# A change to a kernel

A Trainium2 kernel in raw Bass. Each change is traced through the code before it is run; then its result is given, and at the end why.

## The inputs

From the reference program:

~~~python
kernel_name = 'mk_conv_preact_d2_conv_nchw96_8468e6'
~~~

The reference program's inputs, by name, type and shape:

~~~text
x: float32 [4, 96, 256, 256]
L0_conv_Wq: float32 [96, 96]
L0_conv_bq: float32 [96]
L0_conv_Wk: float32 [96, 96]
L0_conv_bk: float32 [96]
L0_conv_Wv: float32 [96, 96]
L0_conv_bv: float32 [96]
L0_conv_Wp: float32 [96, 96]
L0_conv_bp: float32 [96]
L0_conv_lepe_w: float32 [96, 1, 3, 3]
L0_conv_lepe_b: float32 [96]
L1_conv_in_proj_w: float32 [192, 96]
L1_conv_conv_w: float32 [96, 1, 3, 3]
L1_conv_conv_b: float32 [96]
L1_conv_x_proj_w: float32 [2, 8, 96]
L1_conv_dt_proj_w: float32 [2, 96, 6]
L1_conv_dt_proj_b: float32 [2, 96]
L1_conv_A_logs: float32 [192, 1]
L1_conv_Ds: float32 [192]
L1_conv_out_norm_w: float32 [96]
L1_conv_out_norm_b: float32 [96]
L1_conv_out_proj_w: float32 [96, 96]
L1_conv_scale_w: float32 [1, 96, 1, 1]
~~~

## The kernel

This version passes the check below. Parts that the changes do not touch are left out, as marked.

~~~python
from contextlib import ExitStack, contextmanager
import numpy as np
import concourse.bass as bass
from concourse import mybir
F32 = mybir.dt.float32
U32 = mybir.dt.uint32
ALU = mybir.AluOpType
ACT = mybir.ActivationFunctionType
AX = mybir.AxisListType
B, C, H, W = 4, 96, 256, 256
GS = 8
P = GS * GS
GH, GW = H // GS, W // GS
NW = B * GH * GW
# ... lines 15 to 19 left out
R = 6
# ... lines 21 to 23 left out
def unit_constants():
# ... lines 25 to 36 left out
    group = np.kron(np.eye(C // 3), np.ones((3, 3))).astype(np.float32) / np.float32(3)
# ... lines 38 to 42 left out
class Core:
# ... lines 44 to 47 left out
    def sb(self, name, shape, dt=F32):
        return self.ctx.enter_context(self.nc.sbuf_tensor(name, shape, dt))
# ... lines 50 to 54 left out
    def apart(self, eng):
        eng.sem_inc(self.passed, 1)
# ... lines 57 to 63 left out
def setup_weights(core, w):
    nc, d = core.nc, core.d
    with core.stage() as k:
# ... lines 67 to 85 left out
        loads = [
# ... lines 87 to 90 left out
            (w["wd"][C:C + 1, :, :], d["dtb"]), (w["inw"][:], d["in_w_t"]), (w["wo"][:], d["wo_t"]),
# ... lines 92 to 94 left out
        with nc.Block() as block:
            @block.sync
            def _(sp):
                for to, src in loads:
                    sp.dma_start(to, src).then_inc(loaded, 16)
# ... lines 100 to 103 left out
            def _(dve):
                dve.wait_ge(loaded, 16 * len(loads))
                nc.vector.tensor_tensor(bsum[:], bvl[:, 0:1], bvl[:, 1:2], ALU.add).then_inc(summed, 1)
                nc.vector.tensor_tensor(w["dsum"][:], ds[:, 0:1], ds[:, 1:2], ALU.add)
# ... lines 108 to 117 left out
                nc.vector.tensor_tensor(crow[:], p2[0:1, 0:C], bp[:], ALU.add).then_inc(crow_ready, 1)
                dve.wait_ge(powed, 1)
                nc.vector.tensor_scalar(w["nega"][:], aexp[:], -1.0, None, ALU.mult).then_inc(stored, 1)
# ... lines 121 to 135 left out
def image_stats(core, w, stats, pooled, wconv):
# ... lines 137 to 140 left out
    with core.stage() as k:
        xin = k.sb("a_x", [C, SLOTS, RT])
        x_in = [k.sem(f"a_x_in{s}") for s in range(SLOTS)]
# ... lines 144 to 149 left out
        with nc.Block() as block:
            @block.scalar
            def _(act):
                act.sem_inc(copied, 2)
# ... lines 154 to 167 left out
            def _(pe):
                pe.sem_inc(multiplied, 2)
# ... lines 170 to 180 left out
            def _(sp):
                sp.dma_start(shifts[:], d["shifts"]).then_inc(shifts_in, 16)
                with sp.Fori(0, B) as b:
                    with sp.Fori(0, GH // SLOTS) as g:
                        for s in range(SLOTS):
                            sp.wait_ge(x_free, b * GH + g * SLOTS + (s + 1))
                            sp.dma_start(xin[:, s, :], x[:, b, g * SLOTS + s, :]).then_inc(x_in[s], 16)
            @block.vector
            def _(dve):
                dve.sem_inc(x_free, SLOTS)
                with dve.Fori(0, NT // SLOTS) as g:
                    for s in range(SLOTS):
                        dve.wait_ge(x_in[s], g * 16 + 16)
# ... lines 194 to 201 left out
def group_coefficients(core, w, name, stats, gscale, gbias):
    nc = core.nc
    with core.stage() as k:
# ... lines 205 to 210 left out
        step, grouped, rooted = k.sem(name + "step"), k.sem(name + "grouped"), k.sem(name + "rooted")
        per = NT // B * 24
        with nc.Block() as block:
            @block.vector
            def _(dve):
# ... lines 216 to 219 left out
                nc.vector.tensor_tensor(var[:], mv[:, :, 0], mv[:, :, 0], ALU.mult)
                nc.vector.tensor_copy(s2[:, 0, :], mv[:, :, 0]).then_inc(step, 1)
                dve.wait_ge(step, 2)
                nc.vector.tensor_tensor(s2[:, 1, :], var[:], mv[:, :, 1], ALU.add).then_inc(step, 1)
# ... lines 224 to 226 left out
                nc.vector.tensor_tensor(var[:], gs[:, 0, :], gs[:, 0, :], ALU.mult).then_inc(step, 1)
# ... lines 228 to 230 left out
                nc.vector.tensor_scalar(var[:], std[:], GEPS, None, ALU.add).then_inc(step, 1)
# ... lines 232 to 234 left out
                nc.vector.tensor_tensor(std[:], gscale[:], gscale[:], ALU.mult).then_inc(step, 1)
                dve.wait_ge(step, 9)
                nc.vector.scalar_tensor_tensor(mv[:, :, 0], std[:], -0.5, var[:], ALU.mult, ALU.mult).then_inc(step, 1)
                dve.wait_ge(step, 10)
                nc.vector.scalar_tensor_tensor(gscale[:], mv[:, :, 0], 1.5, gscale[:], ALU.add, ALU.mult
                                               ).then_inc(step, 1)
                dve.wait_ge(step, 11)
                nc.vector.scalar_tensor_tensor(gbias[:], gs[:, 0, :], -1.0, gscale[:], ALU.mult, ALU.mult)
# ... lines 243 to 251 left out
def top_windows(core, pooled, gscale, gbias, nbr_w, nbr_i):
    nc = core.nc
    T = NW // 128
    HALF = 1024
    with core.stage() as k:
# ... lines 257 to 266 left out
        ps = [k.ps(f"sim{i}", [128, HALF]) for i in range(4)]
        normed, own_ready, sim, copied, step, kept, exped, fin = (
            k.sem("b_" + n) for n in ("normed", "own_ready", "sim", "copied", "step", "kept", "exped", "fin"))
        Q = NW // HALF
        with nc.Block() as block:
# ... lines 272 to 280 left out
            def _(pe):
                pe.sem_inc(sim, Q)
                pe.wait_ge(normed, 1)
                with pe.Fori(0, T // 2) as i:
                    for u in range(2):
                        pe.wait_ge(own_ready, i * 2 + (u + 1))
                        for q in range(Q):
                            pe.wait_ge(copied, (i * 2 + u) * Q + q)
                            for h in range(2):
                                mm = nc.tensor.matmul(ps[q][:, h * 512:(h + 1) * 512], own[:, u, :],
                                                      pooled[:, q * HALF + h * 512:q * HALF + (h + 1) * 512],
# ... lines 292 to 294 left out
            def _(act):
                act.sem_inc(copied, Q - 1)
                act.sem_inc(kept, 2)
                with act.Fori(0, T // 2) as i:
                    for u in range(2):
                        act.wait_ge(kept, i * 2 + (u + 1))
                        for q in range(Q):
                            act.wait_ge(sim, (i * 2 + u) * Q + (q + 1 + Q))
                            nc.scalar.copy(score[:, u, q * HALF:(q + 1) * HALF], ps[q][:]).then_inc(copied, 1)
                act.wait_ge(step, 1)
                nc.scalar.activation(ex[:], diff[:], ACT.Exp).then_inc(exped, 1)
            @block.vector
            def _(dve):
                for b in range(B):
                    sl = pooled[:, b * GH * GW:(b + 1) * GH * GW]
                    last = nc.vector.tensor_scalar(sl, sl, gscale[:, b:b + 1], gbias[:, b:b + 1],
                                                   ALU.mult, ALU.add)
# ... lines 312 to 327 left out
                dve.wait_ge(exped, 1)
                nc.vector.tensor_reduce(tot[:], ex[:], AX.X, ALU.add).then_inc(step, 1)
# ... lines 330 to 332 left out
                nc.vector.tensor_tensor(nbr_w[:], ex[:], rtot[:].unsqueeze(2).to_broadcast([128, T, TOPK]), ALU.mult)
def window_convs(core, w, wconv, gscale, gbias):
# ... lines 335 to 338 left out
    Q = 8
# ... lines 340 to 344 left out
    with core.stage() as k:
# ... lines 346 to 353 left out
        x_in = [k.sem(f"l_x_in{q}") for q in range(Q)]
        part_out = [k.sem(f"l_part_out{q}") for q in range(Q)]
        xg_out = [k.sem(f"l_xg_out{s}") for s in range(NS)]
        (coef_set, xn_ready, turned, turned_dve, turned_act, conved, conved_dve, conved_act, back, back_out,
         projected, added, ones, freed) = (
            k.sem("l_" + n) for n in ("coef_set", "xn_ready", "turned", "turned_dve", "turned_act", "conved",
                                      "conved_dve", "conved_act", "back", "back_out", "projected", "added",
                                      "ones", "freed"))
# ... lines 362 to 365 left out
        with nc.Block() as block:
            @block.sync
            def _(sp):
                with sp.Fori(0, B) as b:
                    with sp.Fori(0, M) as m:
                        for q in range(Q):
                            sp.wait_ge(freed, (b * M + m) * Q + (q + 1))
                            sp.dma_start(xr[:, q, :], x[:, b, m * Q + q, :]).then_inc(x_in[q], 16)
            @block.scalar
            def _(act):
                act.sem_inc(back_out, 2)
                act.sem_inc(conved_act, 1)
                for s in range(NS):
                    act.sem_inc(xg_out[s], 16)
                with act.Fori(0, B) as b:
# ... lines 381 to 383 left out
                    with act.Fori(0, M) as m:
                        j = b * M + m
                        for q in range(Q + 1):
                            if q < Q:
                                act.wait_ge(x_in[q], j * 16 + 16)
# ... lines 389 to 405 left out
                        for g in range(TG):
                            act.wait_ge(back, j * TG + (g + 1))
                            if g == 0:
                                act.wait_ge(ones, 1)
# ... lines 410 to 413 left out
            def _(dve):
                dve.sem_inc(conved_dve, 1)
                dve.sem_inc(added, 2)
                nc.vector.memset(lc[C:C + 1, :, :], 1.0).then_inc(ones, 1)
                with dve.Fori(0, B * M) as j:
# ... lines 419 to 424 left out
                    for g in range(TG):
                        q, s = g // GPR, g % GPR
                        dve.wait_ge(projected, j * TG + (g + 1))
                        res = xr[:, q, :].rearrange("c (r n k) -> c n r k", r=GS, k=GS)[:, s * 8:(s + 1) * 8]
                        nc.vector.tensor_tensor(res, pw[g % 2][:], res, ALU.add).then_inc(added, 1)
            @block.gpsimd
            def _(pool):
                pool.sem_inc(freed, Q)
                with pool.Fori(0, B * M) as j:
                    for q in range(Q + 1):
# ... lines 435 to 438 left out
                        if q:
                            pool.wait_ge(part_out[q - 1], j * 16 + 16)
                            pool.sem_inc(freed, 1)
            @block.tensor
            def _(pe):
                def project(j, g):
                    pe.wait_ge(back_out, j * TG + (g + 3))
                    pe.wait_ge(added, j * TG + (g + 1))
                    nc.tensor.matmul(pw[g % 2][:].rearrange("c n r k -> c (n r k)"), w["wp1"][:], lc[:, g % 2, :],
                                     start=True, stop=True).then_inc(projected, 1)
                pe.wait_ge(ones, 1)
# ... lines 450 to 484 left out
def attend(core, w, stats, nbr_w, nbr_i, gscale, gbias):
    nc, d = core.nc, core.d
    UW = 16
    UT = UW * P
    N = NW // UW
    UPR = GW // UW
    SLOTS = 4
    BODY = SLOTS * UPR
# ... lines 493 to 496 left out
    assert BODY * UW == 128 and BODY == 2 * QUARTERS
# ... lines 498 to 502 left out
    with core.stage() as k:
# ... lines 504 to 509 left out
        rs = k.sb("d_rs", [128, 2, 8])
# ... lines 511 to 521 left out
        p_o = k.ps("d_p_o", [C, UW, GS, GS])
        xw_in, cx_in, pr_in, x1_out = ([k.sem(f"d_{n}{s}") for s in range(SLOTS)]
                                       for n in ("xw_in", "cx_in", "pr_in", "x1_out"))
        (ones, queries, queries_out, scores, maxed, centred, exped, softmaxed, p_ready, values, values_out,
         turned, turned_out, attended, added, x1_ready) = (
            k.sem("d_" + n) for n in ("ones", "queries", "queries_out", "scores", "maxed", "centred", "exped",
# ... lines 528 to 536 left out
        def mixes(n, i):
            return not isinstance(n, int) or 0 <= n < N - AHEAD * BODY
# ... lines 539 to 541 left out
        def units(step):
            def over(eng):
                for j in range(-2, BODY):
                    step(j, j % BODY, j // BODY, lambda m: m >= 0)
                with eng.Fori(1, T - AHEAD) as i:
                    for k in range(BODY):
                        step(i * BODY + k, k, i, lambda m: True)
                for j in range(N - AHEAD * BODY, N + 3):
                    step(j, j % BODY, j // BODY, lambda m: m < N)
            return over
        def landed(i, k):
            return (i + k // BODY) * 16 + 16
        def slot(k):
            return k % BODY // UPR
        with nc.Block() as block:
# ... lines 557 to 599 left out
            def _(pe):
                def make_queries(n, k, i):
                    if k % UPR == 0:
                        pe.wait_ge(xw_in[slot(k)], landed(i, k))
                    if k % BODY == 0:
                        pe.wait_ge(cur_set, i + k // BODY + 1)
                    wait(pe, queries_out, n)
                    for h in range(2):
                        lo = (k % UPR) * UW + h * 8
                        row = xw[:, slot(k), :].rearrange("c (r n k) -> c n r k", r=GS, k=GS)
# ... lines 610 to 612 left out
                def make_values(n, k, h):
                    wait(pe, values_out, n * 2 + h)
                    for j in range(4):
                        lo = (k % UPR) * UW + (h * 4 + j) * 2
                        mm = nc.tensor.matmul(p_v[:, j * C:(j + 1) * C],
                                              cx[0:C, slot(k), lo:lo + 2, :].rearrange("c n s -> c (n s)"),
                                              w["wvp"][:], start=True, stop=True)
                    mm.then_inc(values, 1)
                def score(n, k, i):
                    if k % UPR == 0:
                        pe.wait_ge(cx_in[slot(k)], landed(i, k))
                    pe.wait_ge(queries_out, n + 1)
                    wait(pe, centred, n - 1)
                    for v in range(UW):
                        half, col = v // 2 % 2, 2 * (v // 4) + v % 2
                        mm = nc.tensor.matmul(p_s[k % 2][half * P:(half + 1) * P, col, :],
                                              tq[:, k % 2, v * P:(v + 1) * P],
                                              cx[:, slot(k), (k % UPR) * UW + v, :], start=True, stop=True)
# ... lines 631 to 639 left out
                def apply(n, k):
# ... lines 641 to 643 left out
                    for j in range(UW // 2):
                        mm = nc.tensor.matmul(
                            p_o[:, 2 * j:2 * j + 2, :, :].rearrange("c n r k -> c (n r k)"), vt[:, k % 2, j, :],
# ... lines 647 to 662 left out
                pe.wait_ge(ones, 1)
                units(step)(pe)
            @block.scalar
            def _(act):
# ... lines 667 to 674 left out
                for s in range(2):
                    act.sem_inc(ctx_done[s], 16)
# ... lines 677 to 683 left out
                act.wait_ge(ones, 1)
                act.wait_ge(spread, 1)
                set_current(0)
                def step(n, k, i, live):
# ... lines 688 to 702 left out
                    if live(n + 1):
                        act.wait_ge(centred, n + 2)
                        e = ex[:, (k + 1) % 2, :, :]
                        nc.scalar.activation(e, e, ACT.Exp, scale=SCALE).then_inc(exped, 1)
                    if mixes(n, i) and k % 2:
                        store_ctx(i + AHEAD, k // 2)
                    if k == BODY - 3 and (not isinstance(n, int) or 0 <= n < N - BODY):
# ... lines 710 to 712 left out
            def _(dve):
                nc.vector.memset(at[:], 0.0)
                nc.vector.memset(cx[C:C + 1, :, :, :], 1.0).then_inc(ones, 1)
                for h in range(QUARTERS):
                    ins = nc.vector.tensor_scalar(every[:, :, h, :], nbr_i[:], float(QUARTERS), float(h),
                                                  ALU.mult, ALU.add)
                ins.then_inc(every_set, 1)
                dve.wait_ge(folded, 1)
                for b in range(B):
                    per = slice(b * (T // B), (b + 1) * (T // B))
                    nc.vector.tensor_copy(scales[:, per], gscale[:, b:b + 1].to_broadcast([C, T // B]))
                    ins = nc.vector.tensor_scalar(biases[:, per], p_t[:, b:b + 1].to_broadcast([C + 1, T // B]),
                                                  w["gb"][:, 0:1], None, ALU.add)
                ins.then_inc(spread, 1)
                def mix(t, h, j):
                    s, wj = h % 2, nbr_w[:, t, j:j + 1]
                    to = rows_near[:, s, 0, :]
                    if j == 0:
                        dve.wait_ge(got[s], t * (QUARTERS // 2 * 16 * TOPK) + (h // 2 + 1) * 16 * TOPK)
                        ins = nc.vector.tensor_scalar(to, to, wj, None, ALU.mult)
                    else:
                        dve.wait_ge(summed, t * (QUARTERS * TOPK) + (h * TOPK + j))
                        ins = nc.vector.scalar_tensor_tensor(to, rows_near[:, s, j, :], wj, to, ALU.mult, ALU.add)
# ... lines 736 to 740 left out
                def step(n, k, i, live):
# ... lines 742 to 751 left out
                    if live(n - 2):
                        o, q = n - 2, k - 2
                        half = q % UPR
                        if half == 0:
                            dve.wait_ge(pr_in[slot(q)], landed(i, q))
                        dve.wait_ge(attended, o + 1)
                        rows = pr[:, slot(q), :].rearrange("c (r w) -> c r w", r=GS)
                        res = rows[:, :, half * 128:half * 128 + 128].rearrange("c r (n k) -> c n r k", k=GS)
                        nc.vector.tensor_tensor(res, p_o[:], res, ALU.add).then_inc(added, 1)
                        dve.wait_ge(added, o + 1)
                        for h in range(2):
                            st = stats[:, bass.ds(o * 12 + h * 6, 6)] if not isinstance(o, int) else \
                                stats[:, o * 12 + h * 6:o * 12 + h * 6 + 6]
                            ins = nc.vector.bn_stats(st, rows[:, h * 4:h * 4 + 4, half * 128:half * 128 + 128])
# ... lines 766 to 768 left out
                    if live(m):
                        dve.wait_ge(exped, m + 1)
                        nc.vector.tensor_reduce(sm[:, s, :], ex[:, s, :, :], AX.X, ALU.add).then_inc(softmaxed, 1)
                        dve.wait_ge(softmaxed, m * 2 + 1)
                        nc.vector.reciprocal(rs[:, s, :], sm[:, s, :]).then_inc(softmaxed, 1)
                        dve.wait_ge(softmaxed, m * 2 + 2)
                        nc.vector.tensor_tensor(pn[:, s, :, :], ex[:, s, :, :],
                                                rs[:, s, :].unsqueeze(2).to_broadcast([128, 8, P]),
                                                ALU.mult).then_inc(p_ready, 1)
# ... lines 778 to 792 left out
HALF = 1024
TILE = 2 * HALF
# ... lines 795 to 799 left out
def image_units(n, body, step, start=lambda b: None, ahead=2, behind=0):
    def over(eng):
        with eng.Fori(0, B) as b:
            start(b)
            for j in range(-ahead, body):
                step(b * n + j, j % body, b, j // body, lambda o, j=j: j + o >= 0)
            with eng.Fori(1, n // body - 1) as i:
                for j in range(body):
                    step(b * n + i * body + j, j, b, i, lambda o: True)
            for j in range(n - body, n + behind):
                step(b * n + j, j % body, b, j // body, lambda o, j=j: 0 <= j + o < n)
    return over
def project_in(core, w, gscale, gbias):
    nc, d = core.nc, core.d
    x1, xc, zs = tokens(d["x1"]), tokens(d["xc"]), tokens(d["zs"])
    PER = NTILE // B
    with core.stage() as k:
# ... lines 817 to 822 left out
        px = [k.ps(f"p_px{i}", [C, HALF]) for i in range(2)]
        pz = [k.ps(f"p_pz{i}", [C, HALF]) for i in range(2)]
        x_in = [k.sem(f"p_x_in{s}") for s in range(4)]
# ... lines 826 to 828 left out
        with nc.Block() as block:
            @block.sync
            def _(sp):
                with sp.Fori(0, NTILE // 4) as i:
                    for s in range(4):
                        sp.wait_ge(made, i * 8 + (2 * s + 2))
                        sp.dma_start(xi[:, s, :], x1[:, i * 4 + s, :]).then_inc(x_in[s], 16)
            @block.tensor
            def _(pe):
                pe.sem_inc(made, 8)
# ... lines 839 to 843 left out
                with pe.Fori(0, B) as b:
                    pe.wait_ge(w_set, b + 1)
                    core.apart(pe)
                    with pe.Fori(0, PER // 4) as i:
                        for s in range(4):
                            pe.wait_ge(x_in[s], b * (PER // 4 * 16) + i * 16 + 16)
                            for h in range(2):
# ... lines 851 to 853 left out
                                for p, lo in ((px, 0), (pz, C)):
                                    for q in range(2):
                                        mm = nc.tensor.matmul(
                                            p[h][:, q * 512:(q + 1) * 512], wcur[:, lo:lo + C],
                                            xi[:, s, h * HALF + q * 512:h * HALF + (q + 1) * 512],
# ... lines 859 to 861 left out
            def _(dve):
                dve.sem_inc(xc_ready, 2)
# ... lines 864 to 867 left out
                with dve.Fori(0, B) as b:
                    dve.wait_ge(made, b * (2 * PER) + 8)
                    nc.vector.tensor_scalar(wcur[:], w["inw"][:], gscale[:, bass.ds(b, 1)], None, ALU.mult
# ... lines 871 to 876 left out
                    with dve.Fori(0, PER // 2) as i:
                        for s in range(2):
                            dve.wait_ge(xc_out[s], b * (PER // 2 * 16) + i * 16)
                            for h in range(2):
                                dve.wait_ge(made, b * (2 * PER) + i * 4 + (2 * s + h + 9))
                                nc.vector.tensor_scalar(xo[:, s, h * HALF:(h + 1) * HALF], px[h][:],
                                                        bcur[:, 0:1], None, ALU.add).then_inc(xc_ready, 1)
            @block.scalar
            def _(act):
                nc.scalar.preload_act_table(ACT.Silu)
                act.sem_inc(zs_ready, 2)
                with act.Fori(0, B) as b:
                    act.wait_ge(b_set, b + 1)
                    with act.Fori(0, PER // 2) as i:
                        for s in range(2):
                            act.wait_ge(zs_out[s], b * (PER // 2 * 16) + i * 16)
                            for h in range(2):
                                act.wait_ge(made, b * (2 * PER) + i * 4 + (2 * s + h + 9))
                                nc.scalar.activation(zo[:, s, h * HALF:(h + 1) * HALF], pz[h][:], ACT.Silu,
                                                     bias=bcur[:, 1:2]).then_inc(zs_ready, 1)
            @block.gpsimd
            def _(pool):
                with pool.Fori(0, NTILE // 2) as i:
                    for s in range(2):
                        for ready, outs, to, src in ((xc_ready, xc_out, xc, xo), (zs_ready, zs_out, zs, zo)):
                            pool.wait_ge(ready, i * 4 + (2 * s + 4))
                            core.apart(pool)
                            pool.dma_start(to[:, i * 2 + s, :], src[:, s, :]).then_inc(outs[s], 16)
# ... lines 905 to 907 left out
def image_convs(core, w):
# ... lines 909 to 916 left out
    with core.stage() as k:
# ... lines 918 to 935 left out
        x_in = [k.sem(f"v_x_in{s}") for s in range(3)]
        u_out = [k.sem(f"v_u_out{s}") for s in range(2)]
        STEPS = 6
        with nc.Block() as block:
            @block.sync
            def _(sp):
# ... lines 942 to 944 left out
                for to, src in loads:
                    sp.dma_start(to, src).then_inc(consts, 16)
                sp.wait_ge(zeroed, 1)
                with sp.Fori(0, C // STEPS) as i:
                    for j in range(STEPS):
                        sp.wait_ge(made, i * (STEPS * GROUPS) + (j + 1) * GROUPS)
                        for t in range(T):
                            sp.dma_start(xi[:, j % 3, t, :, 1:W + 1], halves[i * STEPS + j, :, t, :, :]
                                         ).then_inc(x_in[j % 3], 16)
# ... lines 954 to 964 left out
            def _(dve):
# ... lines 966 to 968 left out
                with dve.Fori(0, C // 2) as i:
                    for s in range(2):
# ... lines 971 to 973 left out
                        for dy in range(3):
                            if dy:
                                dve.wait_ge(built, (i * 2 + s) * 2 + dy)
                            for dx in range(3):
                                tap = taps[:, bass.ds(i * 18 + (s * 9 + dy * 3 + dx), 1)]
                                to = band[:, s, dx, :]
                                if dy == 0:
                                    ins = nc.vector.tensor_scalar(to, rows[:, dy, :], tap, None, ALU.mult)
                                else:
                                    ins = nc.vector.scalar_tensor_tensor(to, rows[:, dy, :], tap, to,
                                                                         ALU.mult, ALU.add)
                            ins.then_inc(banded if dy == 2 else built, 1)
                for dy in range(3):
                    if dy:
                        dve.wait_ge(seam_built, dy)
                    for g in range(NS):
                        for dx in range(3):
                            tap = seam_taps[:, g, dy * 3 + dx:dy * 3 + dx + 1]
                            to = seam_band[:, g, dx, :]
                            if dy == 0:
                                ins = nc.vector.tensor_scalar(to, seams[:, dy, :], tap, None, ALU.mult)
                            else:
                                ins = nc.vector.scalar_tensor_tensor(to, seams[:, dy, :], tap, to,
                                                                     ALU.mult, ALU.add)
                    ins.then_inc(seam_built, 1)
            @block.tensor
            def _(pe):
                pe.sem_inc(made, 3 * GROUPS)
                with pe.Fori(0, C // STEPS) as i:
                    for j in range(STEPS):
                        pe.wait_ge(banded, i * STEPS + (j + 1))
                        pe.wait_ge(x_in[j % 3], (i * 2 + (j // 3 + 1)) * (16 * T))
# ... lines 1006 to 1019 left out
                    for dx in range(3):
                        mm = nc.tensor.matmul(pc[g % (2 * GROUPS)][0:MS, 0, :], seam_band[:, g, dx, :],
                                              seam_x[:, g, dx:dx + W], start=(dx == 0), stop=(dx == 2))
                    mm.then_inc(seam_made, 1)
            @block.scalar
            def _(act):
                nc.scalar.preload_act_table(ACT.Silu)
                act.sem_inc(acted, 2 * GROUPS)
                with act.Fori(0, C // 2) as i:
                    for s in range(2):
                        act.wait_ge(freed, i * 2 + (s + 1))
                        for g in range(GROUPS):
                            act.wait_ge(made, i * (2 * GROUPS) + ((s + 3) * GROUPS + g + 1))
                            nc.scalar.activation(uo[:, s, g // 2, g % 2 * 2:g % 2 * 2 + 2, :],
                                                 pc[s * GROUPS + g][:],
                                                 ACT.Silu, bias=cbc[:, s:s + 1]).then_inc(acted, 1)
                for g in range(NS):
                    act.wait_ge(seam_made, g + 1)
                    nc.scalar.activation(seam_u[:, g, :], pc[g % (2 * GROUPS)][0:MS, 0, :], ACT.Silu,
                                         bias=seam_cb[:, g:g + 1]).then_inc(seam_acted, 1)
            @block.gpsimd
            def _(pool):
                pool.sem_inc(freed, 2)
                with pool.Fori(0, C // 2) as i:
                    for s in range(2):
                        pool.wait_ge(acted, i * (2 * GROUPS) + (s + 3) * GROUPS)
                        for t in range(T):
                            row = t * 128 + t
                            pool.dma_start(u[i * 2 + s, :, row:row + 127, :].rearrange("b p w -> p b w"),
                                           uo[t:t + 127, s, t, :, :]).then_inc(u_out[s], 16)
                        pool.wait_ge(u_out[s], i * (16 * T) + 16 * T)
                        pool.sem_inc(freed, 1)
                for s in range(2):
                    pool.wait_ge(u_out[s], C // 2 * 16 * T)
def scan_pass(core, w, way):
    nc, d = core.nc, core.d
    u, yf, y = tokens(d["u"]), tokens(d["yf"]), tokens(d["y"])
    PER = NTILE // B
    N = 2 * PER
    SLOTS = 4
    BODY = 2 * SLOTS
    DEEP = 4
    n_ = f"s{way}_"
    with core.stage() as k:
        ui = k.sb(n_ + "ui", [C + 1, SLOTS, TILE])
        fi = k.sb(n_ + "fi", [C, SLOTS, TILE]) if way else None
        yo = k.sb(n_ + "yo", [C, 2, TILE])
        ex = k.sb(n_ + "ex", [C, 2, HALF])
        dl = k.sb(n_ + "dl", [C, 2, HALF])
# ... lines 1069 to 1084 stand in the diff
            return b * (PER // SLOTS * 16) + (i + k // BODY) * 16 + 16
        def half(k, n=HALF):
            h = k % 2 if way == 0 else 1 - k % 2
            return slice(h * n, (h + 1) * n)
        def slot(k):
            return k % BODY // 2
        def place(t):
            return t if way == 0 else NTILE - 1 - t
        with nc.Block() as block:
            @block.sync
            def _(sp):
                def load(t, s):
                    sp.dma_start(ui[0:C, s, :], u[:, place(t), :]).then_inc(u_in[s], 16)
# ... lines 1098 to 1104 stand in the diff
                    sp.sem_inc(y_out[s], 16)
                for s in range(SLOTS):
                    load(s, s)
                with sp.Fori(0, NTILE // SLOTS - 1) as i:
                    for s in range(SLOTS):
                        t = i * SLOTS + s
                        store(t, s)
                        load(t + SLOTS, s)
                for s in range(SLOTS):
                    store(NTILE - SLOTS + s, s)
                for s in range(2):
                    sp.wait_ge(y_out[s], NTILE // 2 * 16 + 16)
            @block.tensor
            def _(pe):
                def product(p, lhs, k, rows):
                    for q in range(2):
                        lo = half(k).start + q * 512
                        mm = nc.tensor.matmul(p[:, q * 512:(q + 1) * 512], lhs, ui[0:rows, slot(k), lo:lo + 512],
                                              start=True, stop=True)
                    return mm
                def step(m, k, b, i, live):
                    if live(0):
                        pe.wait_ge(bu, m + 1)
                        product(p_b, w["bc"][:, way, 0, :], k, C).then_inc(b_made, 1)
                    if live(3):
                        kk = k + 3
                        if kk % 2 == 0:
                            pe.wait_ge(u_in[slot(kk)], landed(b, i, kk))
# ... lines 1133 to 1142 stand in the diff
            @block.scalar
            def _(act):
                nc.scalar.preload_act_table_set("natural_log_exp_and_others")
                def step(m, k, b, i, live):
                    kk = k + 2
                    e = ex[:, (k + 3) % 2, :]
                    if live(3):
                        act.wait_ge(raw, m + 4)
                        nc.scalar.activation(e, p_d[(k + 3) % 2][:], ACT.Abs).then_inc(sized, 1)
                    if live(2):
                        act.wait_ge(delta, m + 5)
                        nc.scalar.activation(da[:, kk % DEEP, :], dl[:, kk % 2, :], ACT.Exp,
                                             scale=w["nega"][:, way:way + 1]).then_inc(decays, 1)
# ... lines 1156 to 1162 stand in the diff
                        act.wait_ge(exped, m + 4)
                        nc.scalar.activation(e, e, ACT.Ln, bias=1.0).then_inc(logged, 1)
                units(step)(act)
            @block.gpsimd
            def _(pool):
                def step(m, k, b, i, live):
                    if live(2):
                        kk = k + 2
# ... lines 1171 to 1194 stand in the diff
                    if live(0):
                        d = db[:, k % DEEP, :]
                        dve.wait_ge(gained, m + 1)
                        dve.wait_ge(b_made, m + 1)
                        nc.vector.tensor_tensor(d, d, p_b[:], ALU.mult).then_inc(bu, 1)
                        dve.wait_ge(decays, m + 1)
                    if live(2):
                        kk = k % 2
                        dve.wait_ge(logged, m + 3)
                        nc.vector.scalar_tensor_tensor(dl[:, kk, :], p_d[kk][:], 0.0, ex[:, kk, :],
                                                       ALU.max, ALU.add).then_inc(delta, 1)
                    if live(0):
                        dve.wait_ge(bu, m + 2)
                        r = slice(None) if way == 0 else slice(None, None, -1)
                        before = hs[:, (k + 1) % 2, HALF - 1:HALF] if way == 0 else hs[:, (k + 1) % 2, 0:1]
                        nc.vector.tensor_tensor_scan(hs[:, k % 2, r], da[:, k % DEEP, r], db[:, k % DEEP, r], before,
                                                     ALU.mult, ALU.add).then_inc(scanned, 1)
                        dve.wait_ge(scanned, m + 1)
                        dve.wait_ge(c_made, m + 1)
                        if k % 2 == 0:
# ... lines 1215 to 1226 stand in the diff
    x1, y, zs = tokens(d["x1"]), tokens(d["y"]), tokens(d["zs"])
    out = d["out"].rearrange("b c h w -> c b (h w)").rearrange("c b (t n) -> c b t n", n=TILE)
    PER = NTILE // B
    SLOTS = 4
    BODY = 2 * SLOTS
# ... lines 1232 to 1238 stand in the diff
        p_o = k.ps("o_p_o", [C, HALF])
        y_in, x_in, z_in, out_done = ([k.sem(f"o_{n}{s}") for s in range(SLOTS)]
                                      for n in ("y_in", "x_in", "z_in", "out_done"))
        (eps_set, centred, squared, vared, logged, rooted, normed, affine, gated, projected, finished) = (
            k.sem("o_" + n) for n in ("eps_set", "centred", "squared", "vared", "logged", "rooted", "normed",
                                      "affine", "gated", "projected", "finished"))
        def landed(b, i, k):
            return b * (PER // SLOTS * 16) + (i + k // BODY) * 16 + 16
        def slot(k):
            return k % BODY // 2
        def half(k):
            return slice(k % 2 * HALF, (k % 2 + 1) * HALF)
        with nc.Block() as block:
            @block.sync
            def _(sp):
                def load(t, s):
                    sp.dma_start(yi[:, s, :], y[:, t, :]).then_inc(y_in[s], 16)
                    sp.dma_start(zi[:, s, :], zs[:, t, :]).then_inc(z_in[s], 16)
                    sp.dma_start(xi[:, s, :], x1[:, t, :]).then_inc(x_in[s], 16)
                def tiles(b, i, more):
                    for s in range(SLOTS):
                        t = b * PER + i * SLOTS + s
                        sp.wait_ge(finished, t * 2 + 3)
                        core.apart(sp)
                        sp.dma_start(out[:, b, i * SLOTS + s, :], xi[:, s, :]).then_inc(out_done[s], 16)
                        if more or s == 0:
                            last = (s - 1) % SLOTS
                            sp.wait_ge(out_done[last], b * (PER // SLOTS * 16) + i * 16 + (32 if s else 16))
                            load(t + SLOTS - 1, last)
                for s in range(SLOTS):
                    sp.sem_inc(out_done[s], 16)
                for s in range(SLOTS - 1):
                    load(s, s)
                with sp.Fori(0, B - 1) as b:
                    with sp.Fori(0, PER // SLOTS) as i:
                        tiles(b, i, True)
                with sp.Fori(0, PER // SLOTS - 1) as i:
                    tiles(B - 1, i, True)
                tiles(B - 1, PER // SLOTS - 1, False)
                for s in range(SLOTS):
# ... lines 1279 to 1285 stand in the diff
                                              start=True, stop=True)
                    mm.then_inc(done, 1)
                def step(m, k, b, i, live):
                    if live(2):
                        kk = k + 2
                        if kk % 2 == 0:
# ... lines 1292 to 1306 stand in the diff
                act.wait_ge(eps_set, 1)
                def step(m, k, b, i, live):
                    r = rs[:, (k + 1) % 2, :]
                    if live(1):
                        act.wait_ge(vared, m + 2)
                        nc.scalar.activation(r, p_v[:], ACT.Ln, bias=eps[:, 0:1]).then_inc(logged, 1)
                    if live(2):
                        act.wait_ge(centred, m + 3)
                        nc.scalar.activation(sq[:, k % 2, :], p_y[k % 2][:], ACT.Square).then_inc(squared, 1)
                    if live(1):
                        act.wait_ge(logged, m + 2)
                        nc.scalar.activation(r, r, ACT.Exp, scale=-0.5).then_inc(rooted, 1)
                image_units(N, BODY, step)(act)
            @block.vector
            def _(dve):
                dve.sem_inc(normed, 2)
# ... lines 1323 to 1332 stand in the diff
                    if live(1):
                        kk = (k + 1) % 2
                        dve.wait_ge(rooted, m + 2)
                        dve.wait_ge(gated, m + 1)
                        nc.vector.tensor_tensor(tn[:, kk, :], p_y[kk][:], rs[:, kk, :], ALU.mult).then_inc(normed, 1)
# ... lines 1338 to 1344 stand in the diff
                def step(m, k, b, i, live):
                    if live(1):
                        kk = k + 1
# ... lines 1348 to 1355 stand in the diff
    with ExitStack() as ctx:
        core = Core(nc, ctx, dram)
        w = {n: core.sb("w_" + n, s) for n, s in dict(
            ident=[128, 128], group=[C, C], centre=[C, C], mean=[C, C], g=[C, C + 1], gb=[C + 1, 1],
            wvp=[C, C], wp1=[C + 1, C], lepe=[128, C * 9], wd=[C + 1, 2, C], bc=[C, 2, 2, C],
            nega=[C, 2], dsum=[C, 1], inw=[C, 2 * C], wo=[C, C], onwb=[C, 2], scale=[C, 1]).items()}
        gscale, gbias = core.sb("gscale", [C, B]), core.sb("gbias", [C, B])
        nbr_w = core.sb("nbr_w", [128, NW // 128, TOPK])
        nbr_i = core.sb("nbr_i", [128, NW // 128, TOPK], U32)
        setup_weights(core, w)
        with ExitStack() as early:
            wconv = early.enter_context(nc.sbuf_tensor("wconv", [128, C * 128], F32))
            with ExitStack() as pool:
                stats = pool.enter_context(nc.sbuf_tensor("stats", [C, NT * 24], F32))
                pooled = pool.enter_context(nc.sbuf_tensor("pooled", [C, NW], F32))
                image_stats(core, w, stats, pooled, wconv)
                group_coefficients(core, w, "g0", stats, gscale, gbias)
                top_windows(core, pooled, gscale, gbias, nbr_w, nbr_i)
            if upto < 2:
                return
            window_convs(core, w, wconv, gscale, gbias)
        if upto < 3:
            return
        with ExitStack() as pool:
            stats = pool.enter_context(nc.sbuf_tensor("stats1", [C, NT * 24], F32))
            attend(core, w, stats, nbr_w, nbr_i, gscale, gbias)
            group_coefficients(core, w, "g1", stats, gscale, gbias)
        if upto < 4:
            return
        project_in(core, w, gscale, gbias)
        if upto < 5:
            return
        image_convs(core, w)
        if upto < 6:
            return
        scan_pass(core, w, 0)
        if upto < 7:
            return
        scan_pass(core, w, 1)
        if upto < 8:
            return
        norm_gate_out(core, w)
def declare(nc, d):
    for name, shape in dict(xg=(NW, C * P), ctx=(NW, C * P), part=(C, NT, RT), x1=(C, NT, RT), xc=(C, B * H, W),
                            u=(C, B * H, W), yf=(C, B * L), y=(C, B * L), zs=(C, B * L)).items():
        d[name] = nc.dram_tensor("mid_" + name, shape, F32, kind="Internal").ap()
def arrays(i):
    f = lambda a: np.ascontiguousarray(a)
# ... lines 1404 to 1419 left out
    out.update(seam_taps=f(np.repeat(cw.transpose(1, 0, 2), B * 4, axis=0)),
               seam_cb=f(np.repeat(cbias.T, B * 2, axis=0)))
# ... lines 1422 to 1434 left out
~~~

## The check

Each version is built for the chip and then run in the instruction-level simulator with its race detector on. The run must end, and the outputs must be finite and agree with the reference within bounds. A version can fail by a data race, a semaphore race, a deadlock, NaN or inf, wrong values, a read of memory that it has not written, or a refusal by the build. The simulator fills memory that was never written with NaN and refuses most reads of bytes that still belong to an earlier tile.

## Change 1, to the kernel above

~~~diff
--- before.py
+++ after.py
@@ -1069,16 +1069,16 @@
         da = k.sb(n_ + "da", [C, DEEP, HALF])
         db = k.sb(n_ + "db", [C, DEEP, HALF])
         hs = k.sb(n_ + "hs", [C, 2, HALF])
-        us = k.sb(n_ + "us", [C, DEEP, HALF]) if way else None
+        us = None if way else k.sb(n_ + "us", [C, DEEP, HALF])
         p_d = [k.ps(f"{n_}p_d{i}", [C, HALF]) for i in range(2)]
         p_b = k.ps(n_ + "p_b", [C, HALF])
         p_c = k.ps(n_ + "p_c", [C, HALF])
         u_in, f_in = ([k.sem(f"{n_}{n}{s}") for s in range(SLOTS)] for n in ("u_in", "f_in"))
         y_out = [k.sem(f"{n_}y_out{s}") for s in range(2)]
-        (ones, raw, b_made, c_made, sized, exped, logged, delta, decays, gained, bu, scanned, y_ready, skip, skipped,
+        (ones, raw, b_made, c_made, sized, exped, logged, delta, decays, gained, bu, scanned, y_ready, skip,
          cleared, seen) = (
             k.sem(n_ + n) for n in ("ones", "raw", "b_made", "c_made", "sized", "exped", "logged", "delta", "decays", "gained",
-                                    "bu", "scanned", "y_ready", "skip", "skipped", "cleared", "seen"))
+                                    "bu", "scanned", "y_ready", "skip", "cleared", "seen"))
         def units(step, start=lambda b: None):
             return image_units(N, BODY, step, start, ahead=3)
         def landed(b, i, k):
@@ -1098,7 +1098,7 @@
                     if way:
                         sp.dma_start(fi[:, s, :], yf[:, place(t), :]).then_inc(f_in[s], 16)
                 def store(t, s):
-                    sp.wait_ge(y_ready, t * 2 + 3)
+                    sp.wait_ge(y_ready, t * 2 + (2 + DEEP))
                     core.apart(sp)
                     sp.dma_start((yf if way == 0 else y)[:, place(t), :], yo[:, s % 2, :]).then_inc(y_out[s % 2], 16)
                 for s in range(2):
@@ -1133,10 +1133,7 @@
                         pe.wait_ge(delta, m + 4)
                         product(p_d[kk % 2], w["wd"][:, way, :], kk, C + 1).then_inc(raw, 1)
                     if live(0):
-                        if way:
-                            pe.wait_ge(seen, m + 1)
-                        else:
-                            pe.wait_ge(y_ready, m + 1)
+                        pe.wait_ge(seen, m + 1)
                         product(p_c, w["bc"][:, way, 1, :], k, C).then_inc(c_made, 1)
                 pe.wait_ge(ones, 1)
                 units(step)(pe)
@@ -1156,7 +1153,8 @@
                     if live(3):
                         act.wait_ge(sized, m + 4)
                         nc.scalar.activation(e, e, ACT.Exp, scale=-1.0).then_inc(exped, 1)
-                    if live(2) and way:
+                    if live(2) and way == 0:
+                        act.wait_ge(y_ready, m + 3)
                         nc.scalar.activation(us[:, kk % DEEP, :], ui[0:C, slot(kk), half(kk)], ACT.Identity,
                                              scale=w["dsum"][:, 0:1]).then_inc(skip, 1)
                     if live(3):
@@ -1171,24 +1169,28 @@
                         pool.wait_ge(delta, m + 5)
                         nc.gpsimd.tensor_tensor(db[:, kk % DEEP, :], dl[:, kk % 2, :], ui[0:C, slot(kk), half(kk)],
                                                 ALU.mult).then_inc(gained, 1)
-                        if way:
-                            pool.wait_ge(skip, m + 3)
-                            if kk % 2 == 0:
-                                pool.wait_ge(f_in[slot(kk)], landed(b, i, kk))
-                            us_ = us[:, kk % DEEP, :]
-                            nc.gpsimd.tensor_tensor(us_, us_, fi[:, slot(kk), half(kk)], ALU.add
-                                                    ).then_inc(skipped, 1)
+                    if live(0):
+                        pool.wait_ge(seen, m + 2)
+                        to = yo[:, k // 2 % 2, half(k)]
+                        if way == 0:
+                            pool.wait_ge(skip, m + 1)
+                            more = us[:, k % DEEP, :]
+                        else:
+                            if k % 2 == 0:
+                                pool.wait_ge(f_in[slot(k)], landed(b, i, k))
+                            more = fi[:, slot(k), half(k)]
+                        nc.gpsimd.tensor_tensor(to, to, more, ALU.add).then_inc(y_ready, 1)
                 units(step)(pool)
             @block.vector
             def _(dve):
                 dve.sem_inc(delta, 2)
-                dve.sem_inc(y_ready, 1)
+                dve.sem_inc(y_ready, DEEP)
                 dve.sem_inc(bu, 1)
                 dve.sem_inc(seen, 1)
                 nc.vector.memset(ui[C:C + 1, :, :], 1.0).then_inc(ones, 1)
                 def start(b):
                     last = HALF - 1 if way == 0 else 0
-                    dve.wait_ge(y_ready, b * N + 1)
+                    dve.wait_ge(seen, b * N + 1)
                     nc.vector.memset(hs[:, 1, last:last + 1], 0.0).then_inc(cleared, 1)
                     dve.wait_ge(cleared, b + 1)
                 def step(m, k, b, i, live):
@@ -1215,12 +1217,7 @@
                             dve.wait_ge(y_out[k // 2 % 2], b * (PER // 2 * 16) + i * (SLOTS // 2 * 16)
                                         + (k // 4 * 16 + 16))
                         to = yo[:, k // 2 % 2, half(k)]
-                        nc.vector.tensor_tensor(to, hs[:, k % 2, :], p_c[:], ALU.mult).then_inc(
-                            seen if way else y_ready, 1)
-                        if way:
-                            dve.wait_ge(seen, m + 2)
-                            dve.wait_ge(skipped, m + 1)
-                            nc.vector.tensor_tensor(to, to, us[:, k % DEEP, :], ALU.add).then_inc(y_ready, 1)
+                        nc.vector.tensor_tensor(to, hs[:, k % 2, :], p_c[:], ALU.mult).then_inc(seen, 1)
                 units(step, start)(dve)
 def norm_gate_out(core, w):
     nc, d = core.nc, core.d
@@ -1232,7 +1229,8 @@
     N = 2 * PER
     with core.stage() as k:
         yi, xi, zi = (k.sb("o_" + n, [C, SLOTS, TILE]) for n in ("yi", "xi", "zi"))
-        sq, rs, tn, gt = (k.sb("o_" + n, [C, 2, HALF]) for n in ("sq", "rs", "tn", "gt"))
+        sq, rs, tn = (k.sb("o_" + n, [C, 2, HALF]) for n in ("sq", "rs", "tn"))
+        gt = k.sb("o_gt", [C, 4, HALF])
         eps = k.sb("o_eps", [C, 1])
         p_y = [k.ps(f"o_p_y{i}", [C, HALF]) for i in range(2)]
         p_v = k.ps("o_p_v", [C, HALF])
@@ -1279,7 +1277,7 @@
                     sp.wait_ge(out_done[s], NTILE // SLOTS * 16 + 16)
             @block.tensor
             def _(pe):
-                pe.sem_inc(projected, 1)
+                pe.sem_inc(projected, 4)
                 def product(p, lhs, rhs, done):
                     for q in range(2):
                         mm = nc.tensor.matmul(p[:, q * 512:(q + 1) * 512], lhs, rhs[:, q * 512:(q + 1) * 512],
@@ -1292,15 +1290,15 @@
                             pe.wait_ge(y_in[slot(kk)], landed(b, i, kk))
                         pe.wait_ge(normed, m + 3)
                         product(p_y[kk % 2], w["centre"][:], yi[:, slot(kk), half(kk)], centred)
-                    if live(0):
-                        pe.wait_ge(gated, m + 2)
-                        pe.wait_ge(finished, m + 1)
-                        product(p_o, w["wo"][:], gt[:, k % 2, :], projected)
+                    if live(-1):
+                        pe.wait_ge(gated, m + 1)
+                        pe.wait_ge(finished, m)
+                        product(p_o, w["wo"][:], gt[:, (k - 1) % 4, :], projected)
                     if live(2):
                         pe.wait_ge(squared, m + 3)
                         pe.wait_ge(logged, m + 2)
                         product(p_v, w["mean"][:], sq[:, k % 2, :], vared)
-                image_units(N, BODY, step)(pe)
+                image_units(N, BODY, step, behind=1)(pe)
             @block.scalar
             def _(act):
                 nc.scalar.preload_act_table_set("natural_log_exp_and_others")
@@ -1323,10 +1321,10 @@
                 dve.sem_inc(finished, 1)
                 nc.vector.memset(eps[:], GEPS).then_inc(eps_set, 1)
                 def step(m, k, b, i, live):
-                    if live(-1):
-                        kk = (k - 1) % BODY
-                        dve.wait_ge(x_in[slot(kk)], landed(b, i, k - 1))
-                        dve.wait_ge(projected, m + 1)
+                    if live(-2):
+                        kk = (k - 2) % BODY
+                        dve.wait_ge(x_in[slot(kk)], landed(b, i, k - 2))
+                        dve.wait_ge(projected, m + 3)
                         x = xi[:, slot(kk), half(kk)]
                         nc.vector.scalar_tensor_tensor(x, p_o[:], w["scale"][:, 0:1], x, ALU.mult, ALU.add
                                                        ).then_inc(finished, 1)
@@ -1338,7 +1336,7 @@
                         dve.wait_ge(normed, m + 4)
                         nc.vector.tensor_scalar(tn[:, kk, :], tn[:, kk, :], w["onwb"][:, 0:1], w["onwb"][:, 1:2],
                                                 ALU.mult, ALU.add).then_inc(affine, 1)
-                image_units(N, BODY, step, behind=1)(dve)
+                image_units(N, BODY, step, behind=2)(dve)
             @block.gpsimd
             def _(pool):
                 pool.sem_inc(gated, 1)
@@ -1348,8 +1346,8 @@
                         if kk % 2 == 0:
                             pool.wait_ge(z_in[slot(kk)], landed(b, i, kk))
                         pool.wait_ge(affine, m + 2)
-                        pool.wait_ge(projected, m + 1)
-                        nc.gpsimd.tensor_tensor(gt[:, kk % 2, :], tn[:, kk % 2, :], zi[:, slot(kk), half(kk)],
+                        pool.wait_ge(projected, m + 2)
+                        nc.gpsimd.tensor_tensor(gt[:, kk % 4, :], tn[:, kk % 2, :], zi[:, slot(kk), half(kk)],
                                                 ALU.mult).then_inc(gated, 1)
                 image_units(N, BODY, step)(pool)
 def program(nc, dram, upto=99):
~~~

### Trace

1. The hunks in order.
   - scan_pass allocations: `us` now exists only for way 0; the semaphore `skipped` goes. The target tuple and the name tuple both hold 16 names.
   - `store`: the wait becomes `y_ready, t * 2 + (2 + DEEP)`, with DEEP = 4.
   - PE: `p_c` waits on `seen, m + 1` in both passes.
   - ACT: the `us` product moves to way 0 and gains `act.wait_ge(y_ready, m + 3)`.
   - Pool: the `us + fi` add goes; at `live(0)` it adds `us` or `fi` into `yo` and increments `y_ready`.
   - DVE: `y_ready` starts at 4, `start` waits on `seen`, and the second add goes.
   - norm_gate_out: `gt` has 4 slots, `projected` starts at 4, PE projects index m-1, DVE finishes m-2, Pool waits `projected, m + 2`, with `behind` 1 and 2.

2. Arithmetic of the passes. Formerly y = hs1·c + (u·dsum + yf), with yf = hs0·c. Now yf = hs0·c + u·dsum and y = hs1·c + yf. The sum is the same except for rounding. In way 1 `fi[:, slot(k), half(k)]` uses the same reversed half as `yo`, and `place(t)` maps load and store alike.

3. Scan constants. PER = 65536/2048 = 32, N = 64, NTILE = 128. `y_ready` starts at 4 and rises once per Pool add. Store t waits for 2t+6, which is 2t+2 adds, so both halves of tile t. Tile 0 needs 6 = 4+2; tile 127 needs 260 = 4+256, exactly the total.

4. Can ACT overwrite a slot of `us` still being read? At step m it writes index m+2 into slot (m+2)%4, last read by Pool add m-2. `act.wait_ge(y_ready, m + 3)` counts 4 plus m-1 adds, which is indices 0 to m-2. At m = 2 it waits for 5, which is add 0, and it writes slot 0. At m = -2 and b = 0 it waits for 1, met by the initial 4. The count closes exactly. On the reading side, `pool.wait_ge(skip, m + 1)` covers products 0 to m.

5. Is `yo` ordered between DVE, Pool and DMA? The DVE product of index m raises `seen` to m+2, and Pool waits `seen, m + 2` before reading and writing the same slice. The store follows `y_ready`. DVE's next write to that slot is behind `dve.wait_ge(y_out[k // 2 % 2], ...)`: 16 at k = 0, 32 at k = 4 (tile 2 after store 0). The odd half belongs to the same tile, so that wait covers it too.

6. The removed DVE waits were `seen, m + 2` and `skipped, m + 1`. They ordered the in-place add on DVE, which no longer exists. Do they also protect `hs`? Scan m overwrites `hs[m%2]`, read by product m-2. In step m-1 DVE waited c_made ≥ m, for which PE index m-1 had waited `seen` ≥ m, so products up to m-2 are complete. `start(b)` waits seen ≥ b·64+1, every earlier product, before the memset of `hs[:, 1, last]`. `p_c` at PE index m waits seen ≥ m+1, product m-1, its last reader.

7. Input lifetimes. `load(t + SLOTS, s)` follows store t, hence adds 2t and 2t+1. Those imply the ACT product (by `skip`), the `p_c` products (by `c_made`, then `seen`) and the `gained` reads (DVE waited `gained` before the scan). In way 1 the adds themselves read `fi`, after `f_in[slot(k)]` at `landed(b, i, k)`: tile 0 waits for 16, tile 4 for 32.

8. Cycles in the scan. Pool step m needs delta of m+2 (middle of DVE step m) and `seen` (its end). DVE step m+1 needs `gained` from Pool step m-1. ACT step m needs add m-2, from Pool step m-2, which needs skip m-2 from ACT step m-4. DVE step m needs `logged` from ACT step m-1, hence add m-3. PE step m needs u_in for index m+3; with m = 2t+5 that tile is loaded after store t, which needs only adds up to 2t+1. Each dependence goes backward.

9. Could two engines incrementing `y_ready` make a wait ambiguous? DVE issues `sem_inc(y_ready, DEEP)` before any product; Pool's first add waits on `seen` from a DVE product, which follows it. The 4 are therefore always in place before Pool's increments, so every threshold names one set of adds. `seen` is incremented by DVE alone.

10. Legality. The Pool adds take only SBUF operands, as the Trainium skill's PSUM page requires (GpSimd cannot touch PSUM). All start at partition 0 with 96 rows and fp32. Identity on ACT was already used under the same preload. Way 0 gains 16 KiB per partition to about 120 KiB, way 1 loses 16 KiB; norm_gate_out grows 8 KiB to about 136 KiB. With roughly 10 KiB of weights this is well below the usable 208 KiB.

11. Norm stage, PE. At step m it projects index m-1: `gated, m + 1` is the initial 1 plus m, so index m-1 is gated. `finished, m` is 1 plus m-1, so index m-2 has been read from `p_o`. The slot is (k-1)%4, and at k = 0 that is 3, matching index m-1 because 64 is divisible by 4. With `behind=1`, j = 64 gives k = 0, projecting index 63; live(2) is false there.

12. DVE finish. Index m-2 waits `projected, m + 3` = 4 + (m-1). First, m = 2 waits for 5; last, m = 257 waits for 260 = 4+256. At j = 64, `landed(b, 8, -2)` uses 8 + (-2)//8 = 7, the last round of slot 3, and `(k - 2) % BODY` = 6 gives slot 3. In the middle loop at i = 1, k = 0 it refers to round 0. These agree.

13. Pool `gt`. It writes index m+1 into slot (m+1)%4, last read by projection m-3. `projected, m + 2` = 4 + (m-2), which covers m-3. At m = 3 it waits for 5, projection 0, and reuses slot 0. DVE's `gated, m + 1` still guards the two-slot `tn`.

14. Does the later finish starve the loads? Finish 2t+1 is in DVE step 2t+3 and needs PE step 2t+2, whose centre product uses index 2t+4, tile t+2. That tile loads after store t-1. SP order is therefore satisfied with no cycle. PE step m waits for finish m-2 from DVE step m, which needs PE step m-1. At an image change PE runs j = 64 before j = -2 of the next image, and DVE finishes 62 and 63 before it, so `finished, b·64+1` is reached at PE's j = 1.

15. `xi` reuse: store t waits finished ≥ 2t+3, both halves; the reload waits `out_done`. The second-half wait on `x_in` repeats a value already reached, while the next load is still held by that finish.

16. The riskiest new access is the Pool add into `yo` with the `us` slot ring around it. `pool.wait_ge(seen, m + 2)` and `act.wait_ge(y_ready, m + 3)` close it to the exact count. No fault remains in the printed lines; the forecast is a pass.

Verdict before the run: it passes the check (chance of passing: 90 in 100).

### Result

The version passed the check.

## Why change 1 passed

A near version failed with a data race:

~~~text
RaceCondition: Single-core race (core 0)
WRITE(s0_us) without proper synchronization with prior op READ(s0_us) which is Pool instruction #1129, but this WRITE is only synchronized with Pool instructions through #1128.
Prior Instruction I-8680 :  PL TensorTensor wait:S[s0_skip]>=R[Pool_tmp_8677] out=[dt.float32@s0_yo_set:[[4096, 96], [1, 1024]]] in=[dt.float32@s0_yo_set:[[4096, 96], [1, 1024]], dt.float32@s0_us_set:[[4096, 96], [1, 1024]]] op=AluOpType.add  update:S[s0_y_ready]++1
[cut]
~~~

From that version to this one:

~~~diff
--- before.py
+++ after.py
@@ -1099,5 +1099,5 @@
                         sp.dma_start(fi[:, s, :], yf[:, place(t), :]).then_inc(f_in[s], 16)
                 def store(t, s):
-                    sp.wait_ge(y_ready, t * 2 + 3)
+                    sp.wait_ge(y_ready, t * 2 + (2 + DEEP))
                     core.apart(sp)
                     sp.dma_start((yf if way == 0 else y)[:, place(t), :], yo[:, s % 2, :]).then_inc(y_out[s % 2], 16)
@@ -1155,4 +1155,5 @@
                         nc.scalar.activation(e, e, ACT.Exp, scale=-1.0).then_inc(exped, 1)
                     if live(2) and way == 0:
+                        act.wait_ge(y_ready, m + 3)
                         nc.scalar.activation(us[:, kk % DEEP, :], ui[0:C, slot(kk), half(kk)], ACT.Identity,
                                              scale=w["dsum"][:, 0:1]).then_inc(skip, 1)
@@ -1184,5 +1185,5 @@
             def _(dve):
                 dve.sem_inc(delta, 2)
-                dve.sem_inc(y_ready, 1)
+                dve.sem_inc(y_ready, DEEP)
                 dve.sem_inc(bu, 1)
                 dve.sem_inc(seen, 1)
~~~

The tightest place is the four-slot ring `us`. ACT at step m writes index m+2 into slot (m+2)%4, which Pool's add m-2 read last. `act.wait_ge(y_ready, m + 3)` with `dve.sem_inc(y_ready, DEEP)` counts 4 + (m-1) increments, so adds 0 to m-2 are complete: at m = 2 it needs 5, which is add 0.

The near version lacked that wait. ACT's earlier `act.wait_ge(delta, m + 5)` still orders it after DVE's `delta` for index m+2, which follows DVE's `gained, m + 1`. That covers Pool's `db` product for index m, issued in Pool step m-2 just before add m-2. So the ordering stops one Pool instruction short. The message says just this: a WRITE of `s0_us` against a READ by Pool #1129, synchronized only through #1128; the prior instruction I-8680 is the add with `s0_us` as input. #1128 is likely that `db` product.

The other two hunks keep counts in step: the initial value goes from 1 to 4, and the store's constant from 3 to 6, so store t still waits for 2t+2 adds.

The rule comes from the code's counts and the message: a slot's writer must be ordered after the completion of its last reader, here by a wait on `y_ready`, whose count covers that reader.

On a chip. No chip run of this version is shown, and a pass in the simulator leaves that open.

The trace in hindsight. The forecast was right. Step 4 decided it: it names add m-2 as the last reader of the slot and shows that `y_ready, m + 3` counts exactly through it, the very wait whose absence raced in the near version. Step 3's store count, 2t+6 against an initial 4, and its end value 260 recount correctly, as do the norm-stage counts in steps 11 to 13. Step 10's weight total of roughly 10 KiB fits the printed shapes of `w`, about 9.5 KiB per partition; it leaves out `nbr_w` and `nbr_i`, whose size depends on the unprinted `TOPK`, and the build accepted the sum. The pass settles for the simulator the doubts on cycles (steps 8 and 14) and on the mixed increments of `y_ready` (step 9).

To carry over. When a slot ring's last reader moves to another engine, check that what the writer waits for covers that reader's completion. If the semaphore's initial value changes to fit that wait, recount every other wait on it.
